# A change to a kernel

A Trainium2 kernel in raw Bass. Each change is traced through the code before it is run; then its result is given, and at the end why.

## The inputs

From the reference program:

~~~python
kernel_name = 'mk_dlrm_tower_d1_rec_r8_c0af91'
~~~

The reference program's inputs, by name, type and shape:

~~~text
dense_ctx: float32 [1024, 16]
ids: int32 [1024, 39]
tbl_0: float32 [1000, 16]
tbl_1: float32 [12500, 16]
tbl_2: float32 [1250, 16]
tbl_3: float32 [12500, 16]
tbl_4: float32 [12500, 16]
tbl_5: float32 [125000, 16]
tbl_6: float32 [1250, 16]
tbl_7: float32 [1000, 16]
tbl_8: float32 [1000, 16]
tbl_9: float32 [1250, 16]
tbl_10: float32 [12500, 16]
tbl_11: float32 [1000, 16]
tbl_12: float32 [125000, 16]
tbl_13: float32 [1000, 16]
tbl_14: float32 [12500, 16]
tbl_15: float32 [1000, 16]
tbl_16: float32 [12500, 16]
tbl_17: float32 [12500, 16]
tbl_18: float32 [12500, 16]
tbl_19: float32 [1000, 16]
tbl_20: float32 [125000, 16]
tbl_21: float32 [1250, 16]
tbl_22: float32 [12500, 16]
tbl_23: float32 [12500, 16]
tbl_24: float32 [125000, 16]
tbl_25: float32 [1250, 16]
tbl_26: float32 [12500, 16]
tbl_27: float32 [12500, 16]
tbl_28: float32 [125000, 16]
tbl_29: float32 [125000, 16]
tbl_30: float32 [12500, 16]
tbl_31: float32 [1000, 16]
tbl_32: float32 [1250, 16]
tbl_33: float32 [1250, 16]
tbl_34: float32 [12500, 16]
tbl_35: float32 [12500, 16]
tbl_36: float32 [12500, 16]
tbl_37: float32 [1250, 16]
tbl_38: float32 [12500, 16]
W_top1: float32 [272, 512]
b_top1: float32 [512]
W_top2: float32 [512, 256]
b_top2: float32 [256]
W_top3: float32 [256, 1]
L0_rec_W1: float32 [128, 39, 39]
L0_rec_b1: float32 [128]
L0_rec_W2: float32 [128, 128, 39]
L0_rec_b2: float32 [128]
~~~

## The kernel

This version passes the check below.

~~~python
from contextlib import ExitStack
import numpy as np
import concourse.bass as bass
from concourse import mybir
F32 = mybir.dt.float32
F32R = mybir.dt.float32r
BF16 = mybir.dt.bfloat16
I32 = mybir.dt.int32
ALU = mybir.AluOpType
ACT = mybir.ActivationFunctionType
AX = mybir.AxisListType
P = 128
B, M, D = 1024, 39, 16
S = 128
NCTX, N1, N2 = 16, 512, 256
DC = 4
CH = DC * P
TILES = B // P
CPT = D // DC
CHUNKS = TILES * CPT
PARTS = 3
KP = 3
NF = 7
NK = M // 2 + 1
ML, HL = 4, 32
NG = S // HL
NJ = 10
NSPREAD = 1 + NF + NJ
F_ROWS = [M * min(KP, NK - KP * t) for t in range(NF)]
J_ROWS = [HL * min(ML, M - ML * j) for j in range(NJ)]
WHOLE, BY_DVE, BY_POOL = "whole", "dve", "pool"
F_MODE = [[WHOLE] * NF] * CPT
J_MODE = [[WHOLE] * NJ] * CPT
SEQ = [("T", 0), ("J", 0), ("A", 0), ("F", 0), ("J", 1), ("F", 1), ("J", 2), ("F", 2),
       ("J", 3), ("F", 3), ("J", 4), ("F", 4), ("J", 5), ("F", 5), ("J", 6), ("F", 6),
       ("X1", 0), ("J", 7), ("J", 8), ("J", 9), ("X2", 0)]
NS = len(SEQ)
MLP_AT = {7: 1, 11: 2, 15: 3}
SPREAD_AHEAD = 4
SUB_LAG = 2
X_LAG = 2
ACC_LAG = 3
GATHER_SHARE = {3: range(0, 11), 0: range(11, 22), 1: range(22, 33), 2: range(33, 39)}
PARTS_AT = 14
Z_RING, H_RING = 4, 2
def spread_matrices():
    sel = np.zeros((PARTS * M, NSPREAD, P), np.float32)
    for part in range(PARTS):
        for k in range(KP):
            for h in range(M):
                sel[part * M + h, 0, k * M + h] = 1.0
                for t in range(NF):
                    if KP * t + k < NK:
                        sel[part * M + (h + KP * t + k) % M, 1 + t, k * M + h] = 1.0
        for j in range(NJ):
            for m in range(ML):
                if ML * j + m < M:
                    sel[part * M + ML * j + m, 1 + NF + j, m * HL:(m + 1) * HL] = 1.0
    return sel
def pair_weights(w1):
    w1 = np.asarray(w1)
    ahead = np.zeros((P, NF, S), w1.dtype)
    back = np.zeros((P, NF, S), w1.dtype)
    for t in range(NF):
        for k in range(KP * t, min(KP * t + KP, NK)):
            for h in range(M):
                p = (k - KP * t) * M + h
                ahead[p, t] = w1[:, h, (h + k) % M]
                if k:
                    back[p, t] = w1[:, (h + k) % M, h]
    return ahead, back
def cross_weights(w2):
    w2 = np.asarray(w2)
    out = np.zeros((ML, HL, NJ, NG, S), w2.dtype)
    for j in range(NJ):
        for m in range(ML):
            if ML * j + m < M:
                out[m, :, j] = w2[:, :, ML * j + m].T.reshape(NG, HL, S).transpose(1, 0, 2)
    return out.reshape(P, NJ, NG, S)
def build(nc, dram, tables, out):
    f_split = any(m != WHOLE for row in F_MODE for m in row)
    j_split = any(m != WHOLE for row in J_MODE for m in row)
    with ExitStack() as ctx:
        def sb(name, shape, dt=F32):
            return ctx.enter_context(nc.sbuf_tensor(name, shape, dt))
        def ps(name, shape, dt=F32):
            return ctx.enter_context(nc.psum_tensor(name, shape, dt))
        def sem(name):
            return ctx.enter_context(nc.semaphore(name))
        w2 = sb("w2", [P, NJ, NG, S])
        w2h = sb("w2h", [P, NJ, NG, S], F32R) if j_split else None
        w2l = sb("w2l", [P, NJ, NG, S], F32R) if j_split else None
        w1 = sb("w1", [P, NF, S])
        w1h = sb("w1h", [P, NF, S], F32R) if f_split else None
        w1l = sb("w1l", [P, NF, S], F32R) if f_split else None
        spread = sb("spread", [P, NSPREAD, P], BF16)
        wt1 = sb("wt1", [P, 3, N1])
        wt2 = sb("wt2", [P, N1 // P, N2])
        wt3 = sb("wt3", [P, N2 // P])
        bias1 = sb("bias1", [P, 1])
        bias2 = sb("bias2", [P, 1])
        biast1 = sb("biast1", [P, N1 // P])
        biast2 = sb("biast2", [P, N2 // P])
        ident = sb("ident", [P, P], BF16)
        ctx_t = sb("ctx_t", [P, P])
        idx = sb("idx", [P, M], I32)
        emb = sb("emb", [P, M * D])
        rest = sb("rest", [P, M * D])
        embp = sb("embp", [P, PARTS, M * D], BF16)
        e_t = sb("e_t", [P, 2, CH], BF16)
        a_sb = sb("a_sb", [P, 2, CH])
        zf = sb("zf", [P, Z_RING, CH])
        zfh = sb("zfh", [P, H_RING, CH], F32R) if f_split else None
        zfl = sb("zfl", [P, H_RING, CH], F32R) if f_split else None
        zj = sb("zj", [P, Z_RING, NG, CH])
        zjh = sb("zjh", [P, H_RING, NG, CH], F32R) if j_split else None
        zjl = sb("zjl", [P, H_RING, NG, CH], F32R) if j_split else None
        x1 = sb("x1", [P, 2, CH])
        x1r = sb("x1r", [P, 2, NG, CH])
        x2 = sb("x2", [P, 2, CH])
        acc1 = sb("acc1", [P, CH])
        acc2 = sb("acc2", [P, CH])
        p1 = sb("p1", [P, P])
        p2 = sb("p2", [P, P])
        h1 = sb("h1", [P, N1 // P, P])
        h2 = sb("h2", [P, N2 // P, P])
        y = sb("y", [P, 1])
        w1_back = zj[:, 0, :, :].rearrange("p g n -> p (g n)")[:, 0:NF * S]
        spread_f = zj[:, 1:3, :, :].rearrange("p r g n -> p (r g n)")[0:PARTS * M, 0:NSPREAD * P]
        ident_f = x1[:, 0, 0:P]
        bank_f = ps("bank_f", [P, 2, CH])
        bank_j = ps("bank_j", [P, 2, CH])
        l1_acc = ps("l1_acc", [P, CH])
        l2_acc = ps("l2_acc", [P, 2, CH])
        misc = ps("misc", [P, CH])
        misc_t = misc[:, :].bitcast(BF16)
        in_w2, in_w1, in_small = sem("in_w2"), sem("in_w1"), sem("in_small")
        in_spread, in_ident = sem("in_spread"), sem("in_ident")
        in_idx, in_ctx, in_emb = sem("in_idx"), sem("in_ctx"), sem("in_emb")
        gather_begun, out_done = sem("gather_begun"), sem("out_done")
        spread_ready, w1_summed = sem("spread_ready"), sem("w1_summed")
        w_rounded, w_ready = sem("w_rounded"), sem("w_ready")
        parts_step, parts_done = sem("parts_step"), sem("parts_done")
        transposed, et_ready = sem("transposed"), sem("et_ready")
        f_spread, j_spread, a_copied = sem("f_spread"), sem("j_spread"), sem("a_copied")
        f_made, j_made = sem("f_made"), sem("j_made")
        f_rounded, j_rounded = sem("f_rounded"), sem("j_rounded")
        f_sub = {BY_DVE: sem("f_sub_dve"), BY_POOL: sem("f_sub_pool")}
        j_sub = {BY_DVE: sem("j_sub_dve"), BY_POOL: sem("j_sub_pool")}
        f_used, j_used = sem("f_used"), sem("j_used")
        x1_done, x2_done, x1_spread = sem("x1_done"), sem("x2_done"), sem("x1_spread")
        acc1_done, acc2_done = sem("acc1_done"), sem("acc2_done")
        p1_done, p2_done = sem("p1_done"), sem("p2_done")
        mlp_mm, mlp_act = sem("mlp_mm"), sem("mlp_act")
        def upto(i, q, per_chunk, t=0):
            return i * (CPT * per_chunk) + (q * per_chunk + t)
        def split_upto(modes, kinds, i, q, t):
            n = len(modes[0])
            row = [m in kinds for r in modes for m in r]
            k = q * n + t
            while k < 0:
                i, k = i - 1, k + CPT * n
            while k > CPT * n:
                i, k = i + 1, k - CPT * n
            return i * sum(row) + sum(row[:k])
        def wait(eng, s, value):
            if isinstance(value, int) and value <= 0:
                return
            eng.wait_ge(s, value)
        class Work:
            def __init__(self, modes, made, rounded, sub, used, z, zh, zl):
                self.modes, self.n = modes, len(modes[0])
                self.made, self.rounded, self.sub, self.used = made, rounded, sub, used
                self.z, self.zh, self.zl = z, zh, zl
            def mode(self, q, t):
                k = (q * self.n + t) % (CPT * self.n)
                return self.modes[k // self.n][k % self.n]
            def slot(self, q, t, ring):
                return (q * self.n + t) % ring
            def z_free(self, eng, i, q, t):
                u = t - Z_RING
                mode = self.mode(q, u)
                if mode == WHOLE:
                    wait(eng, self.used, upto(i, q, self.n, u + 1))
                else:
                    wait(eng, self.rounded, split_upto(self.modes, (BY_DVE, BY_POOL), i, q, u + 1))
                    wait(eng, self.sub[mode], split_upto(self.modes, (mode,), i, q, u + 1))
            def part_free(self, eng, i, q, t):
                wait(eng, self.used, upto(i, q, self.n, t - H_RING + 1))
        F = Work(F_MODE, f_made, f_rounded, f_sub, f_used, zf, zfh, zfl)
        J = Work(J_MODE, j_made, j_rounded, j_sub, j_used, zj, zjh, zjl)
        def has(kind, c):
            if c is None:
                return True
            return 0 <= c < CHUNKS if kind in ("J", "X2") else 0 <= c + 1 < CHUNKS
        def item(i, q, c, k):
            dq = k // NS
            kind, t = SEQ[k % NS]
            if not has(kind, None if c is None else c + dq):
                return None
            q += dq
            return kind, t, i, q if kind in ("J", "X2") else q + 1
        LOOP_TILES = TILES - 2
        def run(eng, step):
            step(0, -1, -1)
            step(0, 0, 0)
            step(0, 1, 1)
            with eng.Fori(0, LOOP_TILES) as i:
                for q in range(2, CPT + 2):
                    step(i, q, None)
            for c in range(CPT * LOOP_TILES + 2, CHUNKS + 1):
                step(c // CPT, c % CPT, c)
        def norm(i, q):
            return i + q // CPT, q % CPT
        block = ctx.enter_context(nc.Block())
        @block.sync
        def _(sp):
            sp.dma_start(idx[:, :], dram["ids"][0:P, :]).then_inc(in_idx, 16)
            sp.dma_start(spread_f, dram["spread"]).then_inc(in_spread, 16)
            sp.dma_start(ident_f, dram["ident"]).then_inc(in_ident, 16)
            sp.dma_start(w1[:, :, :], dram["w1_ahead"]).then_inc(in_w1, 16)
            sp.dma_start(w1_back, dram["w1_back"].rearrange("p t s -> p (t s)")).then_inc(in_w1, 16)
            sp.dma_start(w2[:, :, :, :], dram["w2"]).then_inc(in_w2, 16)
            sp.dma_start(wt1[:, 0:2, :], dram["W_top1"][0:2 * S, :].rearrange("(k p) n -> p k n", p=P)
                         ).then_inc(in_small, 16)
            sp.dma_start(wt1[0:NCTX, 2, :], dram["W_top1"][2 * S:, :]).then_inc(in_small, 16)
            sp.dma_start(wt2[:, :, :], dram["W_top2"].rearrange("(k p) n -> p k n", p=P)).then_inc(in_small, 16)
            for dst, name in ((wt3, "W_top3"), (bias1, "b1"), (bias2, "b2"), (biast1, "b_top1"),
                              (biast2, "b_top2")):
                sp.dma_start(dst[:, :], dram[name]).then_inc(in_small, 16)
            def step(i, q, c):
                tile, cq = norm(i, q)
                if cq == CPT - 1 and (c is None or tile + 2 < TILES):
                    rows = bass.ds((tile + 2) * P, P)
                    wait(sp, in_emb, (tile + 2) * (16 * M))
                    sp.dma_start(idx[:, :], dram["ids"][rows, :]).then_inc(in_idx, 16)
                if cq == 0 and (c is None or c > 0):
                    store(tile - 1)
                for k in range(NS):
                    it = item(i, q, c, k - X_LAG)
                    if it and it[0] == "X1":
                        spread_x1(it[2], it[3])
            def spread_x1(i, q):
                s = q % 2
                wait(sp, x1_done, upto(i, q, 1, 1))
                for r in range(ML):
                    for g in range(NG):
                        sp.dma_start(x1r[HL * r:HL * (r + 1), s, g, :], x1[HL * g:HL * (g + 1), s, :]
                                     ).then_inc(x1_spread, 16)
            def store(tile):
                row = tile * P
                wait(sp, mlp_mm, tile * 3)
                sp.dma_start(ctx_t[0:NCTX, :], dram["ctx_t"][:, bass.ds(row, P)]).then_inc(in_ctx, 16)
                sp.wait_ge(mlp_act, tile * 3 + 3)
                sp.dma_start(out[bass.ds(row, P), :], y[:, :]).then_inc(out_done, 16)
            run(sp, step)
            sp.wait_ge(out_done, 16 * TILES)
        @block.gpsimd
        def _(pool):
            def gather(tile, fields):
                for f in fields:
                    if f == 0:
                        wait(pool, parts_done, tile)
                        pool.wait_ge(in_idx, (tile + 1) * 16)
                        pool.sem_inc(gather_begun, 1)
                    nc.gpsimd.indirect_dma_start(
                        out=emb[:, f * D:(f + 1) * D], out_offset=None, in_=tables[f],
                        in_offset=bass.IndirectOffsetOnAxis(ap=idx[:, f:f + 1], axis=0),
                    ).then_inc(in_emb, 16)
            def subtract(w, t, i, q):
                if w.mode(q, t) != BY_POOL:
                    return
                w.part_free(pool, i, q, t)
                pool.wait_ge(w.rounded, split_upto(w.modes, (BY_DVE, BY_POOL), i, q, t + 1))
                zs, hs = w.slot(q, t, Z_RING), w.slot(q, t, H_RING)
                nc.gpsimd.tensor_tensor(w.zl[:, hs], w.z[:, zs], w.zh[:, hs].bitcast(F32),
                                        ALU.subtract).then_inc(w.sub[BY_POOL], 1)
            def step(i, q, c):
                tile, cq = norm(i, q)
                tile += 2 if cq == CPT - 1 else 1
                fields = list(GATHER_SHARE[cq]) if c is None or tile < TILES else []
                for k in range(NS):
                    if fields and k % 2 == 0:
                        gather(tile, [fields.pop(0)])
                    it = item(i, q, c, k - SUB_LAG)
                    if it and it[0] in "FJ":
                        subtract(F if it[0] == "F" else J, it[1], it[2], it[3])
            gather(0, range(M))
            run(pool, step)
        @block.scalar
        def _(act):
            act.wait_ge(in_ident, 16)
            nc.scalar.copy(ident[:, :], ident_f).then_inc(spread_ready, 1)
            act.wait_ge(in_spread, 16)
            nc.scalar.copy(spread[0:PARTS * M, :, :].rearrange("p u n -> p (u n)"), spread_f
                           ).then_inc(spread_ready, 1)
            if f_split:
                act.wait_ge(w1_summed, 1)
                nc.scalar.copy(w1h[:, :, :], w1[:, :, :]).then_inc(w_rounded, 1)
            if j_split:
                act.wait_ge(in_w2, 16)
                nc.scalar.copy(w2h[:, :, :, :], w2[:, :, :, :]).then_inc(w_rounded, 1)
            act.wait_ge(in_small, 16 * 8)
            def copy_transposed(i, q):
                act.wait_ge(transposed, upto(i, q, 1, 1))
                wait(act, j_spread, upto(i, q - 1, NJ))
                nc.scalar.copy(e_t[0:PARTS * M, q % 2, :], misc_t[0:PARTS * M, 0:CH]).then_inc(et_ready, 1)
            def copy_a(i, q):
                act.wait_ge(f_spread, upto(i, q, 1 + NF, 1))
                wait(act, f_made, upto(i, q - 1, NF))
                nc.scalar.copy(a_sb[:, q % 2, :], bank_f[:, 0, :]).then_inc(a_copied, 1)
            def round_z(w, t, i, q):
                if w.mode(q, t) == WHOLE:
                    return
                w.part_free(act, i, q, t)
                act.wait_ge(w.made, upto(i, q, w.n, t + 1))
                nc.scalar.copy(w.zh[:, w.slot(q, t, H_RING)], w.z[:, w.slot(q, t, Z_RING)]
                               ).then_inc(w.rounded, 1)
            def end_layer1(i, q):
                act.wait_ge(f_used, upto(i, q, NF, NF))
                wait(act, x1_spread, upto(i, q - 1, 16 * ML * NG))
                wait(act, acc1_done, upto(i, q - 1, 1))
                wait(act, j_made, upto(i, q - 1, NJ))
                nc.scalar.activation(x1[:, q % 2, :], l1_acc[:, :], ACT.Relu, bias=bias1[:, 0:1]
                                     ).then_inc(x1_done, 1)
            def end_layer2(i, q):
                act.wait_ge(j_used, upto(i, q, NJ, NJ))
                wait(act, acc2_done, upto(i, q - 1, 1))
                nc.scalar.activation(x2[:, q % 2, :], l2_acc[:, q % 2, :], ACT.Relu, bias=bias2[:, 0:1]
                                     ).then_inc(x2_done, 1)
            def mlp(tile, layer):
                act.wait_ge(mlp_mm, tile * 3 + layer)
                if layer == 3:
                    wait(act, out_done, tile * 16)
                    nc.scalar.copy(y[:, :], misc[:, 0:1]).then_inc(mlp_act, 1)
                    return
                dst, bias, n = ((h1, biast1, N1), (h2, biast2, N2))[layer - 1]
                for k in range(n // P):
                    last = nc.scalar.activation(dst[:, k, :], misc[:, k * P:(k + 1) * P], ACT.Relu,
                                                bias=bias[:, k:k + 1])
                last.then_inc(mlp_act, 1)
            def step(i, q, c):
                tile, cq = norm(i, q)
                for k in range(NS):
                    it = item(i, q, c, k)
                    if it and it[0] == "T":
                        copy_transposed(it[2], it[3])
                    if it and it[0] == "A":
                        copy_a(it[2], it[3])
                    if it and it[0] in "FJ":
                        round_z(F if it[0] == "F" else J, it[1], it[2], it[3])
                    it = item(i, q, c, k - X_LAG)
                    if it and it[0] == "X1":
                        end_layer1(it[2], it[3])
                    if it and it[0] == "X2":
                        end_layer2(it[2], it[3])
                    if cq == 0 and (c is None or c > 0) and k in MLP_AT:
                        mlp(tile - 1, MLP_AT[k])
            run(act, step)
        @block.vector
        def _(dve):
            dve.wait_ge(in_w1, 32)
            nc.vector.tensor_tensor(w1[:, :, :].rearrange("p t s -> p (t s)"),
                                    w1[:, :, :].rearrange("p t s -> p (t s)"), w1_back,
                                    ALU.add).then_inc(w1_summed, 1)
            if f_split:
                dve.wait_ge(w1_summed, 1)
                dve.wait_ge(w_rounded, 1)
                nc.vector.tensor_tensor(w1l[:, :, :], w1[:, :, :], w1h[:, :, :].bitcast(F32),
                                        ALU.subtract).then_inc(w_ready, 1)
            if j_split:
                dve.wait_ge(w_rounded, 1 + f_split)
                nc.vector.tensor_tensor(w2l[:, :, :, :], w2[:, :, :, :], w2h[:, :, :, :].bitcast(F32),
                                        ALU.subtract).then_inc(w_ready, 1)
            dve.wait_ge(w1_summed, 1)
            dve.wait_ge(spread_ready, 2)
            def make_parts(tile):
                dve.wait_ge(in_emb, (tile + 1) * (16 * M))
                wait(dve, transposed, tile * CPT)
                nc.vector.tensor_copy(embp[:, 0, :], emb[:, :]).then_inc(parts_step, 1)
                dve.wait_ge(parts_step, tile * 3 + 1)
                nc.vector.tensor_tensor(rest[:, :], emb[:, :], embp[:, 0, :], ALU.subtract
                                        ).then_inc(parts_step, 1)
                dve.wait_ge(parts_step, tile * 3 + 2)
                nc.vector.tensor_copy(embp[:, 1, :], rest[:, :]).then_inc(parts_step, 1)
                dve.wait_ge(parts_step, tile * 3 + 3)
                nc.vector.tensor_tensor(embp[:, 2, :], rest[:, :], embp[:, 1, :], ALU.subtract
                                        ).then_inc(parts_done, 1)
            def make_f(t, i, q):
                dve.wait_ge(f_spread, upto(i, q, 1 + NF, t + 2))
                if t == 0:
                    dve.wait_ge(a_copied, upto(i, q, 1, 1))
                F.z_free(dve, i, q, t)
                nc.vector.tensor_tensor(zf[:, F.slot(q, t, Z_RING), :], a_sb[:, q % 2, :],
                                        bank_f[:, (t + 1) % 2, :], ALU.mult).then_inc(f_made, 1)
            def make_j(t, i, q):
                dve.wait_ge(j_spread, upto(i, q, NJ, t + 1))
                if t == 0:
                    dve.wait_ge(x1_spread, upto(i, q, 16 * ML * NG, 16 * ML * NG))
                J.z_free(dve, i, q, t)
                e_row = bank_j[:, t % 2:t % 2 + 1, :].broadcast_to([P, NG, CH])
                nc.vector.tensor_tensor(zj[:, J.slot(q, t, Z_RING)], x1r[:, q % 2], e_row,
                                        ALU.mult).then_inc(j_made, 1)
            def subtract(w, t, i, q):
                if w.mode(q, t) != BY_DVE:
                    return
                w.part_free(dve, i, q, t)
                dve.wait_ge(w.rounded, split_upto(w.modes, (BY_DVE, BY_POOL), i, q, t + 1))
                zs, hs = w.slot(q, t, Z_RING), w.slot(q, t, H_RING)
                nc.vector.tensor_tensor(w.zl[:, hs], w.z[:, zs], w.zh[:, hs].bitcast(F32),
                                        ALU.subtract).then_inc(w.sub[BY_DVE], 1)
            def sum_d(i, q, x, x_done, acc, acc_done, p, p_done):
                tile, cq = norm(i, q)
                dve.wait_ge(x_done, upto(i, q, 1, 1))
                if cq == 0:
                    wait(dve, p_done, tile)
                    nc.vector.tensor_copy(acc[:, :], x[:, q % 2, :]).then_inc(acc_done, 1)
                    return
                dve.wait_ge(acc_done, upto(i, q, 1))
                nc.vector.tensor_tensor(acc[:, :], acc[:, :], x[:, q % 2, :], ALU.add).then_inc(acc_done, 1)
                if cq == CPT - 1:
                    dve.wait_ge(acc_done, upto(i, q, 1, 1))
                    wait(dve, mlp_mm, tile * 3)
                    nc.vector.tensor_reduce(p[:, :], acc[:, :].rearrange("p (d b) -> p b d", d=DC),
                                            AX.X, ALU.add).then_inc(p_done, 1)
            def step(i, q, c):
                tile, cq = norm(i, q)
                if c == -1:
                    make_parts(0)
                for k in range(NS):
                    it = item(i, q, c, k)
                    if it and it[0] == "F":
                        make_f(it[1], it[2], it[3])
                    if it and it[0] == "J":
                        make_j(it[1], it[2], it[3])
                    it = item(i, q, c, k - SUB_LAG)
                    if it and it[0] in "FJ":
                        subtract(F if it[0] == "F" else J, it[1], it[2], it[3])
                    it = item(i, q, c, k - ACC_LAG)
                    if it and it[0] == "X1":
                        sum_d(it[2], it[3], x1, x1_done, acc1, acc1_done, p1, p1_done)
                    if it and it[0] == "X2":
                        sum_d(it[2], it[3], x2, x2_done, acc2, acc2_done, p2, p2_done)
                    if k == PARTS_AT and cq == 2 and (c is None or tile + 1 < TILES):
                        make_parts(tile + 1)
            run(dve, step)
        @block.tensor
        def _(pe):
            pe.wait_ge(spread_ready, 2)
            pe.wait_ge(w1_summed, 1)
            pe.wait_ge(in_w2, 16)
            wait(pe, w_ready, f_split + j_split)
            pe.wait_ge(in_small, 16 * 8)
            emb_by_d = embp[:, :, :].rearrange("p a (f d) -> p d (a f)", d=D)
            def transpose_chunk(i, q):
                tile, cq = norm(i, q)
                pe.wait_ge(parts_done, tile + 1)
                wait(pe, et_ready, upto(i, q, 1))
                wait(pe, mlp_act, (tile - (1 if cq < 2 else 0)) * 3)
                for d in range(DC):
                    last = nc.tensor.transpose(misc_t[0:PARTS * M, d * P:(d + 1) * P],
                                               emb_by_d[:, cq * DC + d, :], ident[:, :])
                last.then_inc(transposed, 1)
            def spread_f_rows(u, i, q):
                if u == 0:
                    pe.wait_ge(et_ready, upto(i, q, 1, 1))
                if u == 2:
                    pe.wait_ge(a_copied, upto(i, q, 1, 1))
                else:
                    wait(pe, f_made, upto(i, q, NF, u - 2 if u > 2 else u - 1))
                nc.tensor.matmul(bank_f[:, u % 2, :], spread[0:PARTS * M, u, :],
                                 e_t[0:PARTS * M, q % 2, :], start=True, stop=True).then_inc(f_spread, 1)
            def spread_j_rows(t, i, q):
                wait(pe, j_made, upto(i, q, NJ, t - 1))
                nc.tensor.matmul(bank_j[:, t % 2, :], spread[0:PARTS * M, 1 + NF + t, :],
                                 e_t[0:PARTS * M, q % 2, :], start=True, stop=True).then_inc(j_spread, 1)
            def contract(w, t, i, q, acc, rows, tiles):
                mode = w.mode(q, t)
                if mode == WHOLE:
                    pe.wait_ge(w.made, upto(i, q, w.n, t + 1))
                    passes = [(0, 3)]
                else:
                    pe.wait_ge(w.rounded, split_upto(w.modes, (BY_DVE, BY_POOL), i, q, t + 1))
                    passes = [(1, 4), (2, 4), (1, 5)]
                for k, (a, b) in enumerate(passes):
                    if b == 5:
                        pe.wait_ge(w.sub[mode], split_upto(w.modes, (mode,), i, q, t + 1))
                    for g, ops in enumerate(tiles):
                        last = nc.tensor.matmul(acc, ops[a][0:rows], ops[b][0:rows],
                                                start=(t == 0 and k == 0 and g == 0),
                                                stop=(t == w.n - 1 and k == len(passes) - 1
                                                      and g == len(tiles) - 1))
                last.then_inc(w.used, 1)
            def contract_f(t, i, q):
                if t == 0:
                    wait(pe, x1_done, upto(i, q, 1))
                zs, hs = F.slot(q, t, Z_RING), F.slot(q, t, H_RING)
                split = F.mode(q, t) != WHOLE
                contract(F, t, i, q, l1_acc[:, :], F_ROWS[t],
                         [(w1[:, t, :], split and w1h[:, t, :], split and w1l[:, t, :],
                           zf[:, zs, :], split and zfh[:, hs, :], split and zfl[:, hs, :])])
            def contract_j(t, i, q):
                if t == 0:
                    wait(pe, x2_done, upto(i, q - 1, 1))
                zs, hs = J.slot(q, t, Z_RING), J.slot(q, t, H_RING)
                split = J.mode(q, t) != WHOLE
                contract(J, t, i, q, l2_acc[:, q % 2, :], J_ROWS[t],
                         [(w2[:, t, g, :], split and w2h[:, t, g, :], split and w2l[:, t, g, :],
                           zj[:, zs, g, :], split and zjh[:, hs, g, :], split and zjl[:, hs, g, :])
                          for g in range(NG)])
            def mlp(tile, layer):
                if layer == 1:
                    pe.wait_ge(p1_done, tile + 1)
                    pe.wait_ge(p2_done, tile + 1)
                    pe.wait_ge(in_ctx, (tile + 1) * 16)
                    if isinstance(tile, int) and tile == TILES - 1:
                        pe.wait_ge(et_ready, CHUNKS)
                    else:
                        pe.wait_ge(et_ready, upto(tile + 1, 1, 1, 1))
                    src = [(p1[:, :], wt1[:, 0, :]), (p2[:, :], wt1[:, 1, :]),
                           (ctx_t[0:NCTX, :], wt1[0:NCTX, 2, :])]
                    n = N1
                elif layer == 2:
                    pe.wait_ge(mlp_act, tile * 3 + 1)
                    src = [(h1[:, k, :], wt2[:, k, :]) for k in range(N1 // P)]
                    n = N2
                else:
                    pe.wait_ge(mlp_act, tile * 3 + 2)
                    for k in range(N2 // P):
                        last = nc.tensor.matmul(misc[:, 0:1], h2[:, k, :], wt3[:, k:k + 1],
                                                start=(k == 0), stop=(k == N2 // P - 1))
                    last.then_inc(mlp_mm, 1)
                    return
                for o in range(n // P):
                    for k, (x, w) in enumerate(src):
                        last = nc.tensor.matmul(misc[:, o * P:(o + 1) * P], w[:, o * P:(o + 1) * P], x,
                                                start=(k == 0), stop=(k == len(src) - 1))
                last.then_inc(mlp_mm, 1)
            def spread_item(it):
                if it is None:
                    return
                if it[0] == "T":
                    transpose_chunk(it[2], it[3])
                if it[0] == "A":
                    spread_f_rows(0, it[2], it[3])
                if it[0] == "F":
                    spread_f_rows(it[1] + 1, it[2], it[3])
                if it[0] == "J":
                    spread_j_rows(it[1], it[2], it[3])
            def step(i, q, c):
                tile, cq = norm(i, q)
                if c == -1:
                    for k in range(SPREAD_AHEAD):
                        spread_item(item(i, q, c, k))
                for k in range(NS):
                    it = item(i, q, c, k)
                    spread_item(item(i, q, c, k + SPREAD_AHEAD))
                    if it and it[0] == "F":
                        contract_f(it[1], it[2], it[3])
                    if it and it[0] == "J":
                        contract_j(it[1], it[2], it[3])
                    if cq == 0 and (c is None or c > 0) and k in MLP_AT:
                        mlp(tile - 1, MLP_AT[k])
            run(pe, step)
def kernel(**inputs):
    from concourse import bacc
    from concourse.bass_utils import run_bass_kernel_spmd
    nc = bacc.Bacc("TRN2", target_bir_lowering=False, num_devices=1)
    arrays = {}
    def load(name, a):
        a = np.ascontiguousarray(a)
        arrays[name] = a
        return nc.dram_tensor(name, a.shape, mybir.dt.from_np(a.dtype), kind="ExternalInput").ap()
    def columns(a):
        return np.asarray(a).reshape(-1, P).T
    ahead, back = pair_weights(inputs["L0_rec_W1"])
    dram = {
        "ids": load("ids", inputs["ids"]),
        "spread": load("spread_const", spread_matrices().reshape(PARTS * M, NSPREAD * P)),
        "ident": load("ident_const", np.eye(P, dtype=np.float32)),
        "w1_ahead": load("w1_ahead", ahead),
        "w1_back": load("w1_back", back),
        "w2": load("w2_pairs", cross_weights(inputs["L0_rec_W2"])),
        "ctx_t": load("ctx_transposed", np.asarray(inputs["dense_ctx"]).T),
        "W_top1": load("w_top1", inputs["W_top1"]),
        "W_top2": load("w_top2", inputs["W_top2"]),
        "W_top3": load("w_top3", columns(inputs["W_top3"])),
        "b1": load("cin_b1", columns(inputs["L0_rec_b1"])),
        "b2": load("cin_b2", columns(inputs["L0_rec_b2"])),
        "b_top1": load("mlp_b1", columns(inputs["b_top1"])),
        "b_top2": load("mlp_b2", columns(inputs["b_top2"])),
    }
    tables = [load(f"tbl_{f}", inputs[f"tbl_{f}"]) for f in range(M)]
    out = nc.dram_tensor("y_out", (B, 1), F32, kind="ExternalOutput").ap()
    build(nc, dram, tables, out)
    result = run_bass_kernel_spmd(nc, [arrays], core_ids=[0])
    return result.results[0]["y_out"]
~~~

## The check

Each version is built for the chip and then run in the instruction-level simulator with its race detector on. The run must end, and the outputs must be finite and agree with the reference within bounds. A version can fail by a data race, a semaphore race, a deadlock, NaN or inf, wrong values, a read of memory that it has not written, or a refusal by the build. The simulator fills memory that was never written with NaN and refuses most reads of bytes that still belong to an earlier tile.

## Change 1, to the kernel above

~~~diff
--- before.py
+++ after.py
@@ -151,9 +151,11 @@
         x1_done, x2_done, x1_spread = sem("x1_done"), sem("x2_done"), sem("x1_spread")
         acc1_done, acc2_done = sem("acc1_done"), sem("acc2_done")
         p1_done, p2_done = sem("p1_done"), sem("p2_done")
-        mlp_mm, mlp_act = sem("mlp_mm"), sem("mlp_act")
+        mlp_mm, mlp_act, y_free = sem("mlp_mm"), sem("mlp_act"), sem("y_free")
         def upto(i, q, per_chunk, t=0):
             return i * (CPT * per_chunk) + (q * per_chunk + t)
+        def mlp_upto(tile, layer):
+            return (tile + 1) * 3 + layer
         def split_upto(modes, kinds, i, q, t):
             n = len(modes[0])
             row = [m in kinds for r in modes for m in r]
@@ -215,6 +217,9 @@
         block = ctx.enter_context(nc.Block())
         @block.sync
         def _(sp):
+            sp.sem_inc(mlp_mm, 3)
+            sp.sem_inc(mlp_act, 3)
+            sp.sem_inc(y_free, 1)
             sp.dma_start(idx[:, :], dram["ids"][0:P, :]).then_inc(in_idx, 16)
             sp.dma_start(spread_f, dram["spread"]).then_inc(in_spread, 16)
             sp.dma_start(ident_f, dram["ident"]).then_inc(in_ident, 16)
@@ -249,7 +254,7 @@
                                      ).then_inc(x1_spread, 16)
             def store(tile):
                 row = tile * P
-                wait(sp, mlp_mm, tile * 3)
+                sp.wait_ge(mlp_mm, mlp_upto(tile, 0))
                 sp.dma_start(ctx_t[0:NCTX, :], dram["ctx_t"][:, bass.ds(row, P)]).then_inc(in_ctx, 16)
                 sp.wait_ge(mlp_act, tile * 3 + 3)
                 sp.dma_start(out[bass.ds(row, P), :], y[:, :]).then_inc(out_done, 16)
@@ -329,9 +334,9 @@
                 nc.scalar.activation(x2[:, q % 2, :], l2_acc[:, q % 2, :], ACT.Relu, bias=bias2[:, 0:1]
                                      ).then_inc(x2_done, 1)
             def mlp(tile, layer):
-                act.wait_ge(mlp_mm, tile * 3 + layer)
+                act.wait_ge(mlp_mm, mlp_upto(tile, layer))
                 if layer == 3:
-                    wait(act, out_done, tile * 16)
+                    act.wait_ge(y_free, tile + 1)
                     nc.scalar.copy(y[:, :], misc[:, 0:1]).then_inc(mlp_act, 1)
                     return
                 dst, bias, n = ((h1, biast1, N1), (h2, biast2, N2))[layer - 1]
@@ -420,7 +425,7 @@
                 nc.vector.tensor_tensor(acc[:, :], acc[:, :], x[:, q % 2, :], ALU.add).then_inc(acc_done, 1)
                 if cq == CPT - 1:
                     dve.wait_ge(acc_done, upto(i, q, 1, 1))
-                    wait(dve, mlp_mm, tile * 3)
+                    dve.wait_ge(mlp_mm, mlp_upto(tile, 0))
                     nc.vector.tensor_reduce(p[:, :], acc[:, :].rearrange("p (d b) -> p b d", d=DC),
                                             AX.X, ALU.add).then_inc(p_done, 1)
             def step(i, q, c):
@@ -452,11 +457,12 @@
             wait(pe, w_ready, f_split + j_split)
             pe.wait_ge(in_small, 16 * 8)
             emb_by_d = embp[:, :, :].rearrange("p a (f d) -> p d (a f)", d=D)
-            def transpose_chunk(i, q):
+            def transpose_chunk(i, q, c):
                 tile, cq = norm(i, q)
                 pe.wait_ge(parts_done, tile + 1)
                 wait(pe, et_ready, upto(i, q, 1))
-                wait(pe, mlp_act, (tile - (1 if cq < 2 else 0)) * 3)
+                if c is None or c > 0:
+                    pe.wait_ge(mlp_act, mlp_upto(tile - (1 if cq < 2 else 0), 0))
                 for d in range(DC):
                     last = nc.tensor.transpose(misc_t[0:PARTS * M, d * P:(d + 1) * P],
                                                emb_by_d[:, cq * DC + d, :], ident[:, :])
@@ -521,11 +527,11 @@
                            (ctx_t[0:NCTX, :], wt1[0:NCTX, 2, :])]
                     n = N1
                 elif layer == 2:
-                    pe.wait_ge(mlp_act, tile * 3 + 1)
+                    pe.wait_ge(mlp_act, mlp_upto(tile, 1))
                     src = [(h1[:, k, :], wt2[:, k, :]) for k in range(N1 // P)]
                     n = N2
                 else:
-                    pe.wait_ge(mlp_act, tile * 3 + 2)
+                    pe.wait_ge(mlp_act, mlp_upto(tile, 2))
                     for k in range(N2 // P):
                         last = nc.tensor.matmul(misc[:, 0:1], h2[:, k, :], wt3[:, k:k + 1],
                                                 start=(k == 0), stop=(k == N2 // P - 1))
@@ -536,11 +542,11 @@
                         last = nc.tensor.matmul(misc[:, o * P:(o + 1) * P], w[:, o * P:(o + 1) * P], x,
                                                 start=(k == 0), stop=(k == len(src) - 1))
                 last.then_inc(mlp_mm, 1)
-            def spread_item(it):
+            def spread_item(it, c):
                 if it is None:
                     return
                 if it[0] == "T":
-                    transpose_chunk(it[2], it[3])
+                    transpose_chunk(it[2], it[3], c)
                 if it[0] == "A":
                     spread_f_rows(0, it[2], it[3])
                 if it[0] == "F":
@@ -551,10 +557,10 @@
                 tile, cq = norm(i, q)
                 if c == -1:
                     for k in range(SPREAD_AHEAD):
-                        spread_item(item(i, q, c, k))
+                        spread_item(item(i, q, c, k), c)
                 for k in range(NS):
                     it = item(i, q, c, k)
-                    spread_item(item(i, q, c, k + SPREAD_AHEAD))
+                    spread_item(item(i, q, c, k + SPREAD_AHEAD), c)
                     if it and it[0] == "F":
                         contract_f(it[1], it[2], it[3])
                     if it and it[0] == "J":
~~~

### Trace

**Step 1. The diff in order.**
- Semaphores: `y_free` is new. `mlp_upto(tile, layer)` gives `(tile + 1) * 3 + layer`.
- SP start: `sem_inc` of 3 on `mlp_mm`, 3 on `mlp_act`, 1 on `y_free`.
- `store`: the `mlp_mm` wait before the `ctx_t` load becomes `mlp_upto(tile, 0)`. The lines after it are context: the `mlp_act` wait, and the DMA from `y`.
- ACT `mlp`: the `mlp_mm` wait is shifted by 3. The `out_done` wait before writing `y` becomes `y_free >= tile + 1`.
- DVE `sum_d`: the `mlp_mm` wait before `p1`/`p2` is shifted.
- PE `transpose_chunk`: takes `c`. The `mlp_act` wait guarding PSUM `misc` is shifted, and skipped for `c` of -1 and 0.
- PE `mlp`: the layer 2 and 3 waits on `mlp_act` are shifted.
- PE `spread_item` and `step`: `c` is passed through.

No buffer, bank, tag or shape changes.

**Step 2. Can the preset increments be confused with later ones?** SP issues the three increments before any DMA. PE increments `mlp_mm` only after `in_w2` and `in_small`, which come from DMAs issued after the increments. ACT increments `mlp_act` only after waiting for `mlp_mm >= 4`, which needs both the preset and PE's first increment. Totals are therefore 3 + 3·tile + layer for both semaphores, and `mlp_upto` matches them. The presets are ordered ahead of the producers.

**Step 3. `mlp_mm` users.** For tile 0, `store` asks for 3 and gets it from the preset; nothing has used `ctx_t` yet. For tile 1 it asks for 6, which is tile 0's third layer, past the layer 1 read of `ctx_t`. In `sum_d`, tile 0 asks for 3, tile 1 for 6 and tile 7 for 24, the end of tile 6. ACT layer 1 of tile 0 asks for 4, the first PE increment. All equal the old thresholds plus 3.

**Step 4. The transpose guard on `misc`.** Is the skip too wide? The call at `c == -1` covers `item` k = 0..3 of chunk 0 and, later in that step, k + 4 reaching 21, which is T of chunk 1 after norm. The call in step 0 handles T of chunk 2. Before, the first two had tile -1 and value -3, and chunk 2 had value 0, so none waited. In step 1, T of chunk 3 has tile 0 and cq 3: `mlp_upto(0, 0)` = 3, met by the preset. In the loop at i = 0, q = 2, T of chunk 4 has tile 1, cq 0: `mlp_upto(0, 0)` = 3. Chunk 5 gives the same. T of chunk 6 has cq 2: `mlp_upto(1, 0)` = 6, the end of tile 0's tower. The old values were 0, 0 and 3. The guard on `misc` holds.

**Step 5. PE layers 2 and 3.** Tile 0 asks `mlp_act` for 4 and 5, ACT's first and second increments after the preset. `h1` and `h2` are complete then, as ACT is strict FIFO and the increment sits on the last activation. This closes.

**Step 6. The wait that kept its number.** Who puts a value on `mlp_act` before this line of `store`?
`sp.wait_ge(mlp_act, tile * 3 + 3)`
`sp.dma_start(out[bass.ds(row, P), :], y[:, :]).then_inc(out_done, 16)`
For tile 0 it asks for 3. The preset already gives 3, so it holds before ACT has done anything. The `y` copy of tile 0 raises `mlp_act` from 5 to 6. For tile 1 the line asks for 6, which is tile 0's copy, and for tile 7 for 24, tile 6's copy. Each store is released one tile too early.

**Step 7. When does SP reach `store(0)`?** It is reached at i = 0, q = 4 (cq 0, tile 1). Before that, SP issued `spread_x1` of chunk 4 and waited for `x1_done >= 5`. ACT writes `y` of tile 0 at k = 15 of the same chunk step, after many large multiplies and three tower layers. Nothing else holds SP, so the DMA reads `y` before its first write, and memory there is NaN. Only `nc.scalar.copy(y[:, :], misc[:, 0:1])` ever writes `y`.

**Step 8. Is that read ordered with ACT's write?** ACT waits for `mlp_mm >= 6` and `y_free >= 1`; the latter comes from SP's start. The removed wait was on `out_done`, the only completion signal of the `y` DMA. PE's `in_ctx` wait covers the `ctx_t` DMA, issued before the `y` one. Later `x1_spread` DMAs come from the same queue, but the first ones after this store are chunk 5's, issued only at `x1_done >= 6`, which ACT raises after its `y` copy. No chain joins the DMA's read of `y` and ACT's write in either direction. This is an unordered pair on the same SBUF bytes.

**Step 9. `y_free` later on.** Tile 0 needs 1 and has it. Tile 1 needs 2. The only increment printed is `sp.sem_inc(y_free, 1)` at SP's start, outside the loop; `store` increments `in_ctx` and `out_done`, not `y_free`. ACT stops at `mlp(1, 3)` for ever, `mlp_act` stays at 8, PE's next transpose needing 9 stops too, and the run cannot end. This comes a whole tile after the pair of step 8.

**Step 10. Operands.** The added instructions are semaphore operations only; the wait values are affine in the tile register, as the old ones were. No refusal is apparent.

**Step 11. Ranking.** Two faults are certain. The store of tile 0 is released by the preset, so its read of `y` is early and unordered with ACT's write. The hang on `y_free >= 2` comes about four chunks later. With the race detector on, the `y` pair should be reported first. The early read also picks up NaN, so a report of NaN or of unwritten memory is possible in its place, and the hang is what remains if neither stops the run. The forecast is a data race on `y`.

Verdict before the run: it fails with a data race (chance of passing: 2 in 100).

### Result

The version read memory that it had not written, or went out of bounds.

~~~text
RuntimeError: Attempt to read data for sbuf tensor y (id: 35) accessed memory that's uninitialized
~~~

## Trying a fix

Steps 6 and 7 found this: tensor `y` is read uninitialized because `store(0)` waits for `mlp_act` 3, which the preset supplies. The wait needs `mlp_upto(tile, 3)`. Step 9's missing `y_free` increment must also follow each output DMA's `out_done`, restoring the order before ACT's next copy.

~~~diff
--- before.py
+++ after.py
@@ -257,6 +257,8 @@
                 sp.wait_ge(mlp_mm, mlp_upto(tile, 0))
                 sp.dma_start(ctx_t[0:NCTX, :], dram["ctx_t"][:, bass.ds(row, P)]).then_inc(in_ctx, 16)
-                sp.wait_ge(mlp_act, tile * 3 + 3)
+                sp.wait_ge(mlp_act, mlp_upto(tile, 3))
                 sp.dma_start(out[bass.ds(row, P), :], y[:, :]).then_inc(out_done, 16)
+                sp.wait_ge(out_done, tile * 16 + 16)
+                sp.sem_inc(y_free, 1)
             run(sp, step)
             sp.wait_ge(out_done, 16 * TILES)
~~~

The store of tile 0 now waits for 6, reached only by ACT's copy into `y`. SP then waits for that DMA before raising `y_free` to 2, so the copy of tile 1 is ordered after the read. The DMA needs no other engine, so SP's added wait closes no cycle. All `y_free` increments come from SP in program order. The remaining risk is how the race detector treats the presets, which step 2 orders ahead of the producers. Chance of passing: 91 in 100.

The patched version passed the check.

The pass confirms that moving the wait and raising `y_free` after each store together cure both the early read and the later stall; neither edit was run alone, nor the patched version on a chip. It gives up an overlap: SP now stands still in `store` until the output DMA lands, where before ACT waited for it ahead of its next copy and SP only at the end. The final `sp.wait_ge(out_done, 16 * TILES)` thereby becomes redundant.

## Why change 1 failed

A preset must be added to every threshold on its semaphore, since `wait_ge` compares totals; this follows from the code. Before the change, the unshifted `mlp_act` wait ordered each store after the copy, and ACT's `out_done` wait ordered the next copy after the store.

The second rule is that a free-token semaphore needs one increment per reuse, ordered after the DMA's completion.

On a chip, by the code, the stores of tiles 0 and 1 would each be released one tile early, tile 0's before its result exists, and ACT would stall on `y_free >= 2`. Not run.

The trace in hindsight. Step 11 went wrong: "With the race detector on, the `y` pair should be reported first." It assumed, without checking, that an unordered pair outranks an uninitialized read. Step 7 had already shown "the DMA reads `y` before its first write", and the stated check refuses such a read. The read is met when it executes, while ACT's copy still has the three tower layers ahead of it, which start only after `in_ctx`. Step 8's lack of ordering is real by the code, but no run shows it reported.

Steps 2 to 6 recount correctly. Step 9's second fault is also real in the code, though no run reached it alone. The patched version does not have it, since `store` now increments `y_free` after `out_done`.

To carry over. When a semaphore is given a preset, recompute every wait on it, unchanged lines included, and test tile 0 for a wait that the preset alone meets. If such a wait guards the first read of a buffer, and nothing has written the buffer when that read executes, expect a report of the uninitialized read rather than of the race with the later writer.
